# A change to a kernel

A Trainium2 kernel in raw Bass. Each change is traced through the code before it is run; then its result is given, and at the end why.

## The inputs

From the reference program:

~~~python
kernel_name = 'mk_gnn_resnorm_d2_gnn_r8_b1e5bc'
~~~

The reference program's inputs, by name, type and shape:

~~~text
x: float32 [6250, 128]
src: int32 [106250]
dst: int32 [106250]
edge_attr_64: float32 [106250, 64]
edge_weight: float32 [106250]
L0_gnn_w1: float32 [128, 128]
L0_gnn_w2: float32 [128, 128]
L0_gnn_a: float32 [1, 128]
L1_gnn_We1: float32 [64, 128]
L1_gnn_be1: float32 [128]
L1_gnn_We2: float32 [128, 128]
L1_gnn_be2: float32 [128]
L1_gnn_Wt: float32 [1, 128]
L1_gnn_bt: float32 [128]
L1_gnn_Wn1: float32 [256, 128]
L1_gnn_bn1: float32 [128]
L1_gnn_Wn2: float32 [128, 128]
L1_gnn_bn2: float32 [128]
~~~

## The kernel

This version passes the check below. Parts that the changes do not touch are left out, as marked.

~~~python
from contextlib import ExitStack
import concourse.bass as bass
from concourse import mybir
ALU = mybir.AluOpType
ACT = mybir.ActivationFunctionType
F32 = mybir.dt.float32
BF16 = mybir.dt.bfloat16
I32 = mybir.dt.int32
AX = mybir.AxisListType
P = 128
C = 128
NODES = 6250
EDGES = 106250
HEADS = 8
HC = C // HEADS
DC = HEADS + 1
EC = 64
NB = -(-NODES // P)
NCH = 7
NC = NB // NCH
QE = 512
NQ = -(-EDGES // QE)
QP = NQ // 2
TAIL = EDGES - (NQ - 1) * QE
GQ, GT = 3, 12
NG = -(-NQ // GQ)
RG = 4
LASTQ = NQ - (NG - 1) * GQ
W = 64
NP = 6400
HALO = 2
BT = GT + 2 * HALO
NO_NODE = 30000
BIG = float(2 ** 100)
EPS = 1e-5
NT = -(-EDGES // P)
UB = 4
NU = NB // UB
HR = 3
RB = 4
assert NQ // RB - 3 == NB and NU * UB + 1 == NB and NU % HR == 0 and NU % 4 == 0
assert NCH * NC == NB and 2 * QP == NQ and NQ % RB == 0
def is_int(v):
    return isinstance(v, int)
def need(eng, sem, value):
    if is_int(value) and value <= 0:
        return
    eng.wait_ge(sem, value)
def build(nc, x, src, dst, attr, ew, w1, w2, a, We1, be1, We2, be2, Wt, bt, Wn1, bn1, Wn2, bn2,
          hi_d, y_d, rel_d, scan_d, max_d, sum_d, agg_d, out):
    with ExitStack() as ctx:
        def sb(name, shape, dt=F32):
            return ctx.enter_context(nc.sbuf_tensor(name, shape, dt))
        def sem(name):
            return ctx.enter_context(nc.semaphore(name))
        T = sb("T", [P, 2 * NB, 3, C], BF16)
        acc = sb("acc", [P, 2, NP])
        L = sb("L", [P, RG, BT * HEADS])
        G = sb("G", [P, RG, GT * C])
        Dbc = sb("Dbc", [P, RG, GT * P], BF16)
        ohT = sb("ohT", [P, GQ, QE], BF16)
        oh = sb("oh", [P, GT * W])
        msg = sb("msg", [P, GT * C])
        V = sb("V", [P, GQ, QE])
        E = sb("E", [P, GQ, QE])
        Dsc = sb("Dsc", [BT, RG, P + 1])
        X16 = sb("X16", [BT, P])
        link = sb("link", [P, P + 1])
        R1 = sb("R1", [P, P])
        R2 = sb("R2", [P, P])
        R3 = sb("R3", [P, P])
        R4 = sb("R4", [P, P])
        XM = sb("XM", [P, P])
        EXT = sb("EXT", [P, P])
        EXs = sb("EXs", [P, GT, DC])
        R64 = sb("R64", [P, NQ * 4])
        IDX = sb("IDX", [P, NQ * 4], I32)
        idx = sb("idx", [P, RG, GT], I32)
        baseR = sb("baseR", [1, NQ], I32)
        tabR = sb("tabR", [1, NQ], I32)
        ident = sb("ident", [P, P])
        down = sb("down", [P, P])
        up = sb("up", [P, P])
        iotaI = sb("iotaI", [P, W], I32)
        iotaF = sb("iotaF", [P, W])
        pI = sb("pI", [P, 1], I32)
        pF = sb("pF", [P, 1])
        Aw = sb("Aw", [P, HEADS])
        cols = sb("cols", [P, 8])
        W12 = sb("W12", [P, 2 * C])
        wE1 = sb("wE1", [EC, C])
        wE2 = sb("wE2", [P, C])
        wN1 = sb("wN1", [P, 2, C])
        wN2 = sb("wN2", [P, C])
        bn1B = sb("bn1B", [P, C])
        bn2B = sb("bn2B", [P, C])
        st = sb("st", [P, NCH, 6])
        mv = sb("mv", [P, 2, NCH, 2])
        ve = sb("ve", [P, 2, NCH])
        sd = sb("sd", [P, 2, NCH])
        rs = sb("rs", [P, 2, NCH])
        nm = sb("nm", [P, 2, NCH])
        rd = sb("rd", [P, NCH, HEADS])
        TF = T[:, :, :, :].rearrange("p b k c -> p (b k c)").bitcast(F32)
        xN = TF[:, 0:NB * C].rearrange("p (b c) -> p b c", b=NB)
        xT = acc[:, 0, :]
        oh2 = acc[:, 1, 0:2 * QE]
        hjr = acc[:, 1, 2 * QE:2 * QE + 4 * UB * C].rearrange("p (r b c) -> p r b c", r=4, b=UB)
        D4i = G[0:QP, 0, 0:2 * QE].bitcast(I32).rearrange("p (k e) -> p k e", k=2)
        S4i = G[0:QP, 1, 0:2 * QE].bitcast(I32).rearrange("p (k e) -> p k e", k=2)
        D4 = G[0:QP, 2, 0:2 * QE].rearrange("p (k e) -> p k e", k=2)
        S4 = msg[0:QP, 0:2 * QE].rearrange("p (k e) -> p k e", k=2)
        DR = V[0:QP, 0:2, :]
        DS = oh2[0:QP, 0:2 * QE].rearrange("p (k e) -> p k e", k=2)
        P4i = E[0:QP, 0:2, :].bitcast(I32)
        D128 = Dbc[0:QP, 0, 0:2 * QE].rearrange("p (k e) -> p k e", k=2)
        B64i = sb("B64i", [QP, 2], I32)
        B64 = sb("B64", [QP, 2])
        front = oh[0:HALO, 0:P]
        back = oh[0:16, P:2 * P]
        hiS = G[:, 3, 0:HR * UB * C].rearrange("p (r b c) -> p r b c", r=HR, b=UB)
        share = oh[:, 0:C]
        count = link[:, 0:NB]
        unusual = sb("unusual", [1, 1], I32)
        odd = sb("odd", [P, 4])
        halves = Dbc[:, :, :].rearrange("p s e -> p (s e)").bitcast(F32)
        DSTf = halves[:, 0:4 * NQ]
        DSTi = halves[:, 4 * NQ:8 * NQ].bitcast(I32)
        DSTx = halves[:, 8 * NQ:12 * NQ].bitcast(I32)
        LG = acc[:, :, :].rearrange("p k n -> p (k n)")
        hiT, xR, oldR = G[:, 0, 0:C], G[:, 0, C:2 * C], G[:, 0, 2 * C:3 * C + DC]
        newR, R = G[:, 1, 0:C + DC], G[:, 1, 2 * C:3 * C + DC]
        Dc, same, apart = V[:, 0, 0:P], V[:, 0, P:2 * P], V[:, 0, 2 * P:3 * P]
        xRT, u3, uM, atT = V[:, 1, 0:P], V[:, 1, P:2 * P], V[:, 1, 2 * P:3 * P], V[0:EC, 1, 3 * P:4 * P]
        r1T, twT, efT, zR = V[:, 2, 0:P], V[:, 2, P:2 * P], V[:, 2, 2 * P:3 * P], V[:, 2, 3 * P:4 * P]
        LB = msg[:, 0:HEADS * P].rearrange("p (h e) -> p h e", h=HEADS)
        LM = E[:, 0:2, :].rearrange("p k e -> p (k e)").rearrange("p (h e) -> p h e", h=HEADS)
        hR, at0, ew0 = R1[:, :], R2[:, 0:EC], R3[:, :]
        mOld, mTile, mNew, less = (XM[:, i * HEADS:(i + 1) * HEADS] for i in range(4))
        ones, baseF = R4[0:1, :], oh[0:1, 0:NQ]
        X1 = TF[:, 0:NB * C].rearrange("p (b c) -> p b c", b=NB)
        T2 = TF[:, NB * C:3 * NB * C]
        CW = NCH * C
        def chunk_buffers(at):
            return [T2[:, (at + i) * CW:(at + i + 1) * CW].rearrange("p (b c) -> p b c", b=NCH) for i in range(2)]
        xc = chunk_buffers(0)
        xs = chunk_buffers(2)
        yS = chunk_buffers(4)
        x1T = T2[:, 6 * CW:7 * CW]
        T3 = T2[:, 7 * CW:2 * NB * C]
        Yb = T3[:, 0:RB * QE].rearrange("p (r c) -> p r c", r=RB)
        ewB = T3[:, RB * QE:2 * RB * QE].rearrange("p (r c) -> p r c", r=RB)
        atB = T3[:, 2 * RB * QE:2 * RB * QE + RB * 4 * EC].rearrange("p (r c) -> p r c", r=RB)
        atS = msg[0:EC, 0:QE]
        r1S = msg[:, QE:2 * QE]
        twS = G[:, 0, 0:QE]
        efS = G[:, 0, QE:2 * QE]
        zS = G[:, 1, 0:QE]
        hS = G[:, 1, QE:2 * QE]
        ohB = G[:, 2, 0:4 * W]
        accH = acc[:, 0, :]
        accD = acc[0:DC, 1, :]
        ps = [ctx.enter_context(nc.psum_tensor(f"ps{i}", [P, 512], F32)) for i in range(8)]
        s_w = sem("weights_loaded")
        s_col = sem("columns_loaded")
        s_x = [sem(f"x_loaded_{c}") for c in range(NC)]
        s_fill = sem("fills_done")
        s_e = sem("edge_lists_loaded")
        s_row = sem("base_row_loaded")
        s_own = sem("vector_steps")
        s_tab = sem("block_columns_made")
        s_c = sem("constants_made")
        s_c2 = sem("constants_step")
        s_p = sem("prologue_vector_steps")
        s_xt = sem("x_transposed")
        s_xtc = sem("x_transposed_copied")
        s_hp = sem("hi_ready")
        s_hh = sem("hj_ready")
        s_hic = sem("hi_copied")
        s_h1 = sem("hj_first_parts")
        s_hr = sem("hj_remainders")
        s_h2 = sem("hj_second_parts")
        s_h3 = sem("hj_third_parts")
        s_odd = sem("odd_blocks_copied")
        s_hw = [sem(f"hi_written_{i}") for i in range(HR)]
        s_et = sem("edge_lists_transposed")
        s_etc = sem("edge_lists_copied")
        s_sw = sem("scan_lists_written")
        s_zero = sem("accumulators_cleared")
        s_idx = sem("indices_staged")
        s_g = [[sem(f"rows_gathered_{i}_{j}") for j in range(GQ)] for i in range(RG)]
        s_db = [sem(f"block_destinations_loaded_{i}") for i in range(RG)]
        s_ds = [sem(f"scan_destinations_loaded_{i}") for i in range(RG)]
        s_ohT = sem("block_onehots_ready")
        s_u = sem("sums_ready")
        s_v = sem("scaled_sums_ready")
        s_lk = sem("leaky_ready")
        s_log = sem("logits_ready")
        s_lc = sem("logits_copied")
        s_lt = sem("logits_transposed")
        s_lx = sem("links_spread")
        s_mask = sem("links_ready")
        s_r1 = sem("first_scan_done")
        s_sh1 = sem("carry_down_ready")
        s_r2 = sem("second_scan_done")
        s_r3 = sem("third_scan_done")
        s_sh2 = sem("carry_up_ready")
        s_r4 = sem("fourth_scan_done")
        s_xm = sem("max_subtracted")
        s_exp = sem("exponentials_ready")
        s_ext = sem("exponentials_transposed")
        s_exs = sem("exponentials_copied")
        s_oh = sem("window_onehots_ready")
        s_msg = sem("messages_ready")
        s_agg = sem("aggregates_ready")
        s_acc = sem("aggregates_added")
        s_m = {n: sem("mid_" + n) for n in ("gT", "dmax", "rd", "gat", "xs", "st", "mv", "ve", "sd", "rs", "nm",
                                            "x1", "xT", "xTc", "y", "ys", "cl")}
        s_mx = [sem(f"mid_x_loaded_{i}") for i in range(2)]
        s_yw = [sem(f"y_written_{i}") for i in range(2)]
        s_gy = [sem(f"y_gathered_{i}") for i in range(RB)]
        s_at = [sem(f"attributes_loaded_{i}") for i in range(RB)]
        s_ew = [sem(f"edge_weights_loaded_{i}") for i in range(RB)]
        s_b = {n: sem("edge_" + n) for n in ("at", "atc", "h1", "r1", "ef", "tw", "efs", "z", "zs", "h", "oh",
                                             "agg", "acc", "idx", "cl")}
        s_share = sem("shares_ready")
        s_x2 = sem("shares_added")
        s_f = {n: sem("last_" + n) for n in ("o", "xs", "st", "mv", "ve", "sd", "rs", "nm", "x1")}
        s_out = [sem(f"output_written_{i}") for i in range(2)]
        s_flag = sem("edges_judged")
        s_odd_q = sem("oddities_found")
        s_odd_s = sem("oddities_summed")
        s_pre = {"ones": s_oh, "base": s_exs, "dst": s_db[0], "rows": s_db[1], "fill": s_db[2], "tables": s_ds[0]}
        s_1 = {"turn": s_g[0][0], "idx": s_ds[1], "rows": s_g[0][1], "dc": s_g[0][2], "xt": s_g[1][0],
               "dt": s_g[1][1], "xc": s_g[1][2], "u": s_u, "v": s_v, "e": s_lk, "log": s_log, "lc": s_lc,
               "apart": s_mask, "lb": s_ohT, "lt": s_lt, "lm": s_r1, "tm": s_r2, "new": s_r3,
               "stored": s_g[2][0]}
        s_2 = {"turn": s_g[2][1], "idx": s_r4, "rows": s_g[2][2], "dc": s_sh1, "dt": s_sh2, "same": s_lx,
# ... lines 239 to 248 left out
        def unit_of(unit, part, blocks):
            flat = T[:, :, :, :].rearrange("p b k c -> p b (k c)")
            if is_int(unit):
                return flat[:, 2 * UB * unit:2 * UB * unit + 2 * blocks:2, part * C:(part + 1) * C]
            return flat[:, bass.ds(2 * UB * unit, blocks, 2), part * C:(part + 1) * C]
        def passed(eng, name):
            eng.sem_inc(s_passed[name], 1)
        def quads(g):
            return LASTQ if is_int(g) and g == NG - 1 else GQ
        def run_steps(eng, step):
            for g in range(RG):
                step(g, g % RG, g // RG)
            turns = (NG - 1 - RG) // RG - 1
            with eng.Fori(0, turns) as k:
                for i in range(RG):
                    step(RG * k + RG + i, i, k + 1)
            for g in range(RG + RG * turns, NG + 2):
                step(g, g % RG, g // RG)
        def stage(g, lag):
            if is_int(g):
                return g - lag if 0 <= g - lag < NG else None
            return g - lag
        def later(q, lag):
            if is_int(q):
                return q - lag if 0 <= q - lag < NQ else None
            return q - lag
        def slot(r, k, lag):
            d = r - lag
            return d % RB, k + d // RB
        def run_edges(eng, edge):
            for q in range(2 * RB):
                edge(q, q % RB, q // RB)
            with eng.Fori(2, NQ // RB - 1) as k:
                for r in range(RB):
                    edge(k * RB + r, r, k)
            for q in range(NQ - RB, NQ + 4):
                edge(q, q % RB, q // RB)
        @block.sync
        def _(sp):
            sp.dma_start(W12[:, 0:C], w1).then_inc(s_w, 16)
            sp.dma_start(W12[:, C:2 * C], w2).then_inc(s_w, 16)
            FB = NB - 1
# ... lines 291 to 358 left out
                def step(g, s, n):
                    f = stage(g, 0)
                    if f is not None:
                        need(sp, s_ohT, GQ * (f - RG + 1))
                        cnt = quads(f) * QE
                        sp.dma_start(Dbc[:, s, 0:cnt],
                                     rel_d[bass.ds(f * (GQ * QE), cnt)].rearrange("(o e) -> o e", o=1)
                                     .to_broadcast([P, cnt])).then_inc(s_db[s], 16)
                        need(sp, s_lx, f - RG + 1)
                        passed(sp, "sp")
                        sp.dma_start(Dsc[:, s, :], bass.AP(scan_d.tensor, f * (GT * P), [[P, BT], [1, P + 1]])
                                     ).then_inc(s_ds[s], 16)
                run_steps(sp, step)
                sp.wait_ge(s_acc, 2 * NQ)
            def load_x(c):
                if c >= NC:
                    return
                need(sp, s_m["xs"], c - 1)
                b1 = min((c + 1) * NCH, FB)
                if b1 < (c + 1) * NCH:
                    sp.dma_start(xc[c % 2][0:NODES - FB * P, NCH - 1, :], x[FB * P:NODES, :]).then_inc(s_mx[c % 2], 16)
                sp.dma_start(xc[c % 2][:, 0:b1 - c * NCH, :],
                             x[c * CW:b1 * P, :].rearrange("(b p) c -> p b c", p=P)).then_inc(s_mx[c % 2], 16)
# ... lines 382 to 392 left out
                def load_tile(t, n):
                    sp.wait_ge(s_3["turn"], t + 1)
                    passed(sp, "sp")
                    sp.dma_start(at0[0:n, :], attr[bass.ds(t * P, n), :]).then_inc(s_3["at"], 16)
                    sp.dma_start(ew0[:, 0:n], ew[bass.ds(t * P, n)].rearrange("(o e) -> o e", o=1)
                                 .to_broadcast([P, n])).then_inc(s_3["ew"], 16)
# ... lines 399 to 468 left out
                def gathered(row, table, k, done):
                    pool.indirect_dma_start(out=row, out_offset=None, in_=table,
                                            in_offset=bass.IndirectOffsetOnAxis(ap=idx[:, 0, k:k + 1], axis=0)
                                            ).then_inc(done, 16)
                def scattered(row, table, done):
                    pool.indirect_dma_start(out=table, out_offset=bass.IndirectOffsetOnAxis(ap=idx[:, 0, 1:2], axis=0),
                                            in_=row, in_offset=None).then_inc(done, 16)
# ... lines 476 to 502 left out
                def step(g, s, n):
                    f = stage(g, 0)
                    if f is None:
                        return
                    pool.wait_ge(s_idx, f + 1)
                    need(pool, s_msg, f - RG + 1)
                    passed(pool, "pool")
                    for t in range(quads(f) * 4):
                        pool.indirect_dma_start(
                            out=G[:, s, t * C:(t + 1) * C], out_offset=None, in_=hi_d[:, :],
                            in_offset=bass.IndirectOffsetOnAxis(ap=idx[:, s, t:t + 1], axis=0)).then_inc(s_g[s][t // 4], 16)
# ... lines 514 to 517 left out
                def gathered(row, table, k):
                    pool.indirect_dma_start(out=row, out_offset=None, in_=table,
                                            in_offset=bass.IndirectOffsetOnAxis(ap=idx[:, 0, k:k + 1], axis=0)
                                            ).then_inc(s_3["rows"], 16)
# ... lines 522 to 535 left out
                def gather_y(q, r):
                    pool.wait_ge(s_b["idx"], q + 1)
                    need(pool, s_b["zs"], q - RB + 1)
                    passed(pool, "pool")
                    for t in range(4):
                        pool.indirect_dma_start(
                            out=Yb[:, r, t * C:(t + 1) * C], out_offset=None, in_=y_d[:, :],
                            in_offset=bass.IndirectOffsetOnAxis(ap=idx[:, r, t:t + 1], axis=0)).then_inc(s_gy[r], 16)
# ... lines 544 to 548 left out
        HJ = [ps[5], ps[0], ps[1], ps[2]]
        U = ps[0:3]
        Lp, LTp, EXp, AG = ps[3], ps[4], ps[5], ps[6:8]
        shp = EXp[:, P:P + 2]
        @block.scalar
        def _(act):
# ... lines 555 to 559 left out
            def keep_hi(unit, r, k, blocks=UB):
                act.wait_ge(s_hp, unit + 1)
                need(act, s_hw[r], 16 * k)
                act.activation(hiS[:, r, 0:blocks, :].rearrange("p b c -> p (b c)"), ps[2 + r][:, 0:blocks * C],
                               ACT.Copy).then_inc(s_hic, 1)
# ... lines 565 to 570 left out
            def stage_idx(f, s):
                cnt = quads(f) * 4
                act.activation(idx[:, s, 0:cnt], IDX[:, bass.ds(f * GT, cnt)], ACT.Copy).then_inc(s_idx, 1)
# ... lines 574 to 576 left out
            def second_part(unit, r, blocks=UB):
                act.wait_ge(s_hr, unit + 1)
                act.activation(unit_of(unit, 1, blocks), hjr[:, r, 0:blocks, :], ACT.Copy).then_inc(s_h2, 1)
            def first_part(unit, r, blocks=UB):
                act.wait_ge(s_hh, unit + 1)
                act.activation(unit_of(unit, 0, blocks), HJ[r][:, 0:blocks * C].rearrange("p (b c) -> p b c", b=blocks),
                               ACT.Copy).then_inc(s_h1, 1)
# ... lines 584 to 596 left out
                def stage_rows(t, lists, done):
                    for k, rows in enumerate(lists):
                        ins = act.activation(idx[:, 0, k:k + 1], rows[:, bass.ds(t, 1)], ACT.Copy)
                    ins.then_inc(done, 1)
# ... lines 601 to 614 left out
            with act.Else():
                def step(g, s, n):
                    f, b, p = stage(g, 0), stage(g, 1), stage(g, 2)
                    nq = quads(f) if f is not None else 0
                    def scaled(j):
                        if j >= nq:
                            return
                        act.wait_ge(s_u, f * GQ + j + 1)
                        need(act, s_lk, (f - 1) * GQ + j + 1)
                        act.activation(V[:, j, :], U[j][:, :], ACT.Copy, scale=0.3).then_inc(s_v, 1)
                    def keep(of, at, j):
                        if of is None or j >= quads(of):
                            return
                        act.wait_ge(s_log, of * GQ + j + 1)
                        logit = Lp[:, j * 32:(j + 1) * 32]
                        half = HALO * HEADS
                        if j == 0 and (not is_int(of) or of):
                            act.activation(L[:, (at - 1) % RG, BT * HEADS - half:BT * HEADS], logit[:, 0:half], ACT.Copy)
                        if j == GQ - 1:
                            act.activation(L[:, (at + 1) % RG, 0:half], logit[:, half:2 * half], ACT.Copy)
                        act.activation(L[:, at, half + j * 32:half + (j + 1) * 32], logit, ACT.Copy).then_inc(s_lc, 1)
# ... lines 636 to 658 left out
            def scale_rows(c, S, src_x, dst_x):
                act.wait_ge(S["nm"], c + 1)
                for i in range(NCH):
                    ins = act.activation(dst_x[:, i, :], src_x[:, i, :], ACT.Identity,
                                         bias=nm[:, c % 2, i:i + 1], scale=rs[:, c % 2, i:i + 1])
                ins.then_inc(S["x1"], 1)
            def deviation(c, S):
                act.wait_ge(S["ve"], c + 1)
                act.activation(sd[:, c % 2, :], ve[:, c % 2, :], ACT.Sqrt).then_inc(S["sd"], 1)
# ... lines 668 to 688 left out
                def stage_b(q, r):
                    act.activation(idx[:, r, 0:4], IDX[:, bass.ds(q * 4, 4)], ACT.Copy).then_inc(s_b["idx"], 1)
# ... lines 691 to 716 left out
        def _(dve):
            steps = [0]
            def settled(ins):
                steps[0] += 1
                ins.then_inc(s_own, 1)
                dve.wait_ge(s_own, steps[0])
# ... lines 723 to 772 left out
            def remainder(unit, r, blocks=UB):
                dve.wait_ge(s_h1, unit + 1)
                hj = HJ[r][:, 0:blocks * C].rearrange("p (b c) -> p b c", b=blocks)
                dve.tensor_tensor(hjr[:, r, 0:blocks, :], hj, unit_of(unit, 0, blocks),
                                  ALU.subtract).then_inc(s_hr, 1)
            def third_part(unit, r, blocks=UB):
                dve.wait_ge(s_h2, unit + 1)
                dve.tensor_tensor(unit_of(unit, 2, blocks), hjr[:, r, 0:blocks, :], unit_of(unit, 1, blocks),
                                  ALU.subtract).then_inc(s_h3, 1)
# ... lines 782 to 810 left out
                def spread_destination(t, S):
                    dve.wait_ge(S["turn"], t + 1)
                    dve.tensor_copy(Dc, DSTf[:, bass.ds(t, 1)].to_broadcast([P, P])).then_inc(S["dc"], 1)
                    dve.wait_ge(S["dc"], t + 1)
                    dve.wait_ge(S["dt"], t + 1)
# ... lines 816 to 855 left out
            with dve.Else():
                def block_onehot(f, s, n, j):
                    if j == 0:
                        dve.wait_ge(s_db[s], 16 * (n + 1))
                    need(dve, s_u, (f - 1) * GQ + j + 1)
                    dve.tensor_scalar(ohT[:, j, :], Dbc[:, s, j * QE:(j + 1) * QE], pF[:, 0:1], None,
                                      ALU.is_equal).then_inc(s_ohT, 1)
                for j in range(GQ):
                    block_onehot(0, 0, 0, j)
                def step(g, s, n):
# ... lines 866 to 868 left out
                    def leaky(j):
                        if j >= nq:
                            return
                        dve.wait_ge(s_v, f * GQ + j + 1)
                        need(dve, s_log, (f - 1) * GQ + j + 1)
                        dve.tensor_tensor(E[:, j, :], U[j][:, :], V[:, j, :], ALU.max).then_inc(s_lk, 1)
                    def add(j):
                        if p is None or j >= quads(p):
                            return
                        dve.wait_ge(s_agg, p * GQ + j + 1)
                        need(dve, s_acc, 2 * (p * GQ + j))
                        base = dve.value_load(baseR[0:1, bass.ds(p * GQ + j, 1)], min_val=0, max_val=NODES - 1)
                        w_ = acc[:, 0, bass.ds(base, W)]
                        dve.tensor_tensor(w_, AG[j % 2][:, 0:W], w_, ALU.add).then_inc(s_acc, 1)
                        w_ = accD[:, bass.ds(base, W)]
                        dve.tensor_tensor(w_, AG[j % 2][0:DC, W:2 * W], w_, ALU.add).then_inc(s_acc, 1)
                    def nxt(j):
                        if j < nxq:
                            block_onehot(nx, (s + 1) % RG, n + (s + 1) // RG, j)
                        if is_int(g) and g == 0:
                            dve.memset(acc[:, 1, j * NP // GQ:(j + 1) * NP // GQ], 0.0).then_inc(s_zero, 1)
# ... lines 890 to 935 left out
            def moments(c, S):
                dve.wait_ge(S["xs"], c + 1)
                for i in range(NCH):
                    ins = dve.bn_stats(st[:, i, :], xs[c % 2][:, i, :])
                ins.then_inc(S["st"], 1)
                dve.wait_ge(S["st"], c + 1)
                need(dve, S["x1"], c - 1)
                for i in range(NCH):
                    ins = dve.bn_aggr(mv[:, c % 2, i, :], st[:, i, :])
                ins.then_inc(S["mv"], 1)
                dve.wait_ge(S["mv"], c + 1)
                dve.tensor_scalar(ve[:, c % 2, :], mv[:, c % 2, :, 1], EPS, None, ALU.add).then_inc(S["ve"], 1)
            def factors(c, S):
                dve.wait_ge(S["sd"], c + 1)
                dve.reciprocal(rs[:, c % 2, :], sd[:, c % 2, :]).then_inc(S["rs"], 1)
                dve.wait_ge(S["rs"], c + 1)
                dve.scalar_tensor_tensor(out=nm[:, c % 2, :], in0=mv[:, c % 2, :, 0], scalar=-1.0,
                                         in1=rs[:, c % 2, :], op0=ALU.mult, op1=ALU.mult).then_inc(S["nm"], 1)
            BANKS = ((0, 4), (4, NCH - 4))
# ... lines 955 to 959 left out
                                      1e-30, None, ALU.max).then_inc(s_m["dmax"], 1)
                    dve.tensor_copy(count[:, c * NCH:(c + 1) * NCH],
                                    ps[6][:, 0:NCH * DC].rearrange("p (b h) -> p b h", h=DC)[:, :, 0])
                    dve.wait_ge(s_m["dmax"], c + 1)
                    dve.reciprocal(rd[:, :, :], rd[:, :, :]).then_inc(s_m["rd"], 1)
                    dve.wait_ge(s_m["rd"], c + 1)
                    need(dve, s_m["x1"], c - 1)
                    for k, (b0, n) in enumerate(BANKS):
                        ins = dve.tensor_tensor(
                            xs[c % 2][:, b0:b0 + n, :].rearrange("p b (h c) -> p (b h) c", c=HC),
                            ps[k][:, 0:n * C].rearrange("p (a c) -> p a c", c=HC),
                            rd[:, b0:b0 + n, :].rearrange("p b h -> p (b h)").unsqueeze(2)
                            .to_broadcast([P, n * HEADS, HC]), ALU.mult)
                    ins.then_inc(s_m["gat"], 1)
                    dve.wait_ge(s_m["gat"], c + 1)
                    dve.wait_ge(s_mx[c % 2], 16 * (c // 2 + 1) + 16 * (c == NC - 1))
                    dve.tensor_tensor(xs[c % 2], xs[c % 2], xc[c % 2], ALU.add).then_inc(s_m["xs"], 1)
                    moments(c, s_m)
                if c >= 2:
                    dve.wait_ge(s_m["y"], c - 1)
                    need(dve, s_yw[c % 2], 16 * ((c - 2) // 2))
                    for k, (b0, n) in enumerate(BANKS):
                        ins = dve.tensor_tensor(yS[c % 2][:, b0:b0 + n, :],
                                                ps[4 + k][:, 0:n * C].rearrange("p (b c) -> p b c", b=n),
                                                bn1B[:, :].unsqueeze(1).to_broadcast([P, n, C]), ALU.add)
                    ins.then_inc(s_m["ys"], 1)
                if c < NC:
                    factors(c, s_m)
            def add_shares(b):
                dve.tensor_scalar(share, bn2B[:, :], count[:, bass.ds(b, 1)], None,
                                  ALU.mult).then_inc(s_share, 1)
                dve.wait_ge(s_share, b + 1)
                row = X1[:, bass.ds(b, 1), :].rearrange("p b c -> p (b c)")
                dve.scalar_tensor_tensor(out=row, in0=row, scalar=2.0, in1=share, op0=ALU.mult,
                                         op1=ALU.add).then_inc(s_x2, 1)
            dve.memset(accH, 0.0).then_inc(s_m["cl"], 1)
            dve.wait_ge(s_m["cl"], 1)
            with dve.If(dve.value_load(unusual[0:1, 0:1], min_val=0, max_val=4 * P) > 0):
                with dve.Fori(0, NT) as t:
                    spread_destination(t, s_3)
                    dve.tensor_scalar(same, ps[1][:, 0:P], Dc[:, 0:1], None, ALU.is_equal).then_inc(s_3["same"], 1)
                    dve.wait_ge(s_3["t"], t + 1)
                    dve.tensor_copy(atT, ps[0][0:EC, 0:P]).then_inc(s_3["tc"], 1)
                    dve.wait_ge(s_3["ef"], t + 1)
                    dve.wait_ge(s_3["tw"], t + 1)
                    dve.scalar_tensor_tensor(out=efT, in0=ps[3][:, 0:P], scalar=cols[:, 2:3], in1=twT,
                                             op0=ALU.add, op1=ALU.mult).then_inc(s_3["efs"], 1)
                    dve.wait_ge(s_3["z"], t + 1)
                    dve.wait_ge(s_3["rows"], 32 * (t + 1))
                    dve.tensor_tensor(zR, ps[4][:, 0:C], hiT, ALU.add).then_inc(s_3["zs"], 1)
                    dve.wait_ge(s_3["sum"], t + 1)
                    dve.tensor_tensor(newR[:, 0:C], ps[5][:, 0:C], oldR[:, 0:C], ALU.add).then_inc(s_3["new"], 1)
                with dve.Fori(0, NB) as b:
                    add_shares(b)
                    dve.wait_ge(s_x2, b + 1)
                dve.wait_ge(s_3["turn"], NT + 1)
                dve.sem_inc(s_3["back"], 1)
                with dve.Fori(0, NB) as b:
                    dve.wait_ge(s_3["bt"], b + 1)
                    dve.tensor_copy(accH[:, bass.ds(b * P, P)], ps[0][:, 0:P]).then_inc(s_3["back"], 1)
            with dve.Else():
                def edge(q, r, k):
                    g4, z, e = later(q, 4), later(q, 3), later(q, 2)
                    t = later(q, 0)
                    if g4 is not None:
                        dve.wait_ge(s_b["agg"], g4 + 1)
                        need(dve, s_b["acc"], g4)
                        base = dve.value_load(baseR[0:1, bass.ds(g4, 1)], min_val=0, max_val=NODES - 1)
                        w_ = accH[:, bass.ds(base, W)]
                        dve.tensor_tensor(w_, ps[4][:, 0:W], w_, ALU.add).then_inc(s_b["acc"], 1)
                    if z is not None:
                        rr, kk = slot(r, k, 3)
                        dve.wait_ge(s_gy[rr], 64 * (kk + 1))
                        dve.wait_ge(s_b["z"], z + 1)
                        need(dve, s_b["h"], z)
                        dve.tensor_tensor(zS, ps[3][:, :], Yb[:, rr, :], ALU.add).then_inc(s_b["zs"], 1)
                        need(dve, s_b["agg"], z)
                        dve.tensor_tensor(ohB.rearrange("p (t n) -> p t n", n=W),
                                          iotaF[:, :].unsqueeze(1).to_broadcast([P, 4, W]),
                                          R64[:, bass.ds(z * 4, 4)].unsqueeze(2).to_broadcast([P, 4, W]),
                                          ALU.is_equal).then_inc(s_b["oh"], 1)
                    if e is not None:
                        dve.wait_ge(s_b["ef"], e + 1)
                        dve.wait_ge(s_b["tw"], e + 1)
                        need(dve, s_b["z"], e)
                        dve.scalar_tensor_tensor(out=efS, in0=ps[2][:, :], scalar=cols[:, 2:3], in1=twS,
                                                 op0=ALU.add, op1=ALU.mult).then_inc(s_b["efs"], 1)
                    if t is not None:
                        dve.wait_ge(s_b["at"], t + 1)
                        need(dve, s_b["h1"], t)
                        dve.tensor_copy(atS, ps[0][0:EC, :]).then_inc(s_b["atc"], 1)
                    if not is_int(q) and r == 0:
                        add_shares(k - 2)
                    if is_int(q) and q == NQ - 2:
                        dve.wait_ge(s_b["tw"], NQ - RB)
                        dve.memset(atB[:, RB - 1, :], 0.0)
                        dve.memset(ewB[:, RB - 1, :], 0.0).then_inc(s_b["cl"], 1)
                run_edges(dve, edge)
            dve.wait_ge(s_x2, NB)
            for c in range(NC + 1):
                if c < NC:
                    dve.wait_ge(s_f["o"], c + 1)
                    need(dve, s_f["x1"], c - 1)
                    for k, (b0, n) in enumerate(BANKS):
                        ins = dve.tensor_tensor(
                            xs[c % 2][:, b0:b0 + n, :].rearrange("p b c -> p (b c)"),
                            X1[:, c * NCH + b0:c * NCH + b0 + n, :].rearrange("p b c -> p (b c)"),
                            ps[2 * (c % 2) + k][:, 0:n * C], ALU.add)
                    ins.then_inc(s_f["xs"], 1)
                    moments(c, s_f)
                    factors(c, s_f)
        @block.tensor
        def _(pe):
            pe.wait_ge(s_c, 5)
            for c in range(NC):
                pe.wait_ge(s_x[c], 16 * (1 + (c == NC - 1)))
                need(pe, s_xtc, 2 * (c - 1))
                for i in range(NCH):
                    ins = pe.transpose(ps[2 * (c % 2) + i // 4][:, (i % 4) * P:(i % 4 + 1) * P],
                                       xN[:, c * NCH + i, :], ident[:, :])
                ins.then_inc(s_xt, 1)
            pe.wait_ge(s_xtc, 2 * NC)
            pe.wait_ge(s_fill, 10)
            pe.wait_ge(s_w, 32)
            def project(unit, banks, turns, half, copied, done):
                need(pe, copied, unit - turns + 1)
                for b in range(unit * UB, min((unit + 1) * UB, NB)):
                    c0 = b % UB * C
                    ins = pe.matmul(banks[unit % turns][:, c0:c0 + C], xT[:, b * C:(b + 1) * C],
                                    W12[:, half * C:(half + 1) * C], start=True, stop=True)
                ins.then_inc(done, 1)
            for u in range(NU + 1):
                project(u, ps[2:2 + HR], HR, 0, s_hic, s_hp)
            pe.wait_ge(s_odd_q, 1)
            pe.matmul(ps[5][0:1, 0:1], odd[0:QP, 3:4], iotaF[0:QP, 1:2], start=True, stop=True).then_inc(s_odd_s, 1)
            for i in range(4):
                lst, k = i // 2, i % 2
                need(pe, s_etc, i - 1)
                for j in range(4):
                    ins = pe.transpose(ps[6 + i % 2][:, j * QP:(j + 1) * QP],
                                       (S4, DR)[lst][:, k, j * P:(j + 1) * P], ident[0:QP, 0:QP])
                ins.then_inc(s_et, 1)
            pe.wait_ge(s_flag, 1)
            for u in range(NU + 1):
                if u == 3:
                    pe.wait_ge(s_hic, NU + 1)
                project(u, HJ, 4, 1, s_hr, s_hh)
            pe.wait_ge(s_hr, NU + 1)
            with pe.If(pe.value_load(unusual[0:1, 0:1], min_val=0, max_val=4 * P) > 0):
                pe.wait_ge(s_pre["ones"], 1)
                pe.wait_ge(s_pre["base"], 1)
                pe.matmul(ps[0][:, 0:NQ], ones, baseF, start=True, stop=True).then_inc(s_pre["dst"], 1)
                def turn_destination(t, S):
                    pe.wait_ge(S["dc"], t + 1)
                    passed(pe, "pe")
                    pe.transpose(ps[1][:, 0:P], Dc, ident[:, :]).then_inc(S["dt"], 1)
                with pe.Fori(0, NT) as t:
                    turn_destination(t, s_1)
                    pe.wait_ge(s_1["rows"], 48 * (t + 1))
                    passed(pe, "pe")
                    pe.transpose(ps[0][:, 0:P], xR, ident[:, :]).then_inc(s_1["xt"], 1)
                    pe.wait_ge(s_1["xc"], t + 1)
                    passed(pe, "pe")
                    pe.matmul(ps[2][:, 0:P], hiT, ident[:, :], is_transpose=True, start=True, stop=False,
                              skip_group_check=True)
                    pe.matmul(ps[2][:, 0:P], W12[:, C:2 * C], xRT, start=False, stop=True,
                              skip_group_check=True).then_inc(s_1["u"], 1)
                    pe.wait_ge(s_1["e"], t + 1)
                    passed(pe, "pe")
                    pe.matmul(ps[3][:, 0:HEADS], uM, Aw[:, :], start=True, stop=True).then_inc(s_1["log"], 1)
                    pe.wait_ge(s_1["lb"], t + 1)
                    passed(pe, "pe")
                    for h in range(HEADS):
                        ins = pe.transpose(ps[4 + h // 4][:, h % 4 * P:(h % 4 + 1) * P], LB[:, h, :], ident[:, :])
                    ins.then_inc(s_1["lt"], 1)
                with pe.Fori(0, NT) as t:
                    turn_destination(t, s_2)
                    pe.wait_ge(s_2["same"], t + 1)
                    pe.wait_ge(s_2["r"], t + 1)
                    passed(pe, "pe")
                    pe.matmul(ps[0][:, 0:C + DC], same, R, start=True, stop=True).then_inc(s_2["sum"], 1)
                with pe.Fori(0, NB) as b:
                    pe.wait_ge(s_2["loaded"], 16 * (b + 1))
                    passed(pe, "pe")
                    pe.transpose(ps[0][:, 0:P], oldR[:, 0:C], ident[:, :])
                    pe.matmul(ps[1][0:DC, 0:P], oldR[:, C:C + DC], ident[:, :], start=True, stop=True
                              ).then_inc(s_2["t"], 1)
                pe.wait_ge(s_2["back"], NB + 1)
            with pe.Else():
                def step(g, s, n):
                    f, b, p = stage(g, 0), stage(g, 1), stage(g, 2)
                    nq = quads(f) if f is not None else 0
                    def sums(j, of=None, lj=0):
                        if j >= nq:
                            logits(of, lj)
                            return
                        lone = of is None or lj >= quads(of)
                        if not lone:
                            pe.wait_ge(s_lk, of * GQ + lj + 1)
                            need(pe, s_lc, of * GQ + lj)
                        pe.wait_ge(s_g[s][j], 64 * (n + 1))
                        q = f * GQ + j
                        pe.wait_ge(s_ohT, q + 1)
                        need(pe, s_lk, (f - 1) * GQ + j + 1)
                        col = pe.value_load(tabR[0:1, bass.ds(q, 1)], min_val=0, max_val=(2 * NB - 1) * 3 * C)
                        for i in range(4):
                            t = 4 * j + i
                            pe.matmul(U[j][:, i * P:(i + 1) * P], G[:, s, t * C:(t + 1) * C], ident[:, :],
                                      is_transpose=True, start=(i == 0), stop=False, skip_group_check=True)
                            if not lone:
                                ins = logit(lj, i)
                        if not lone:
                            ins.then_inc(s_log, 1)
                        for part in range(3):
                            ins = pe.matmul(U[j][:, :], flatT[:, bass.ds(col + part * C, C)], ohT[:, j, :],
                                            start=False, stop=(part == 2), skip_group_check=True)
                        ins.then_inc(s_u, 1)
                    def logit(j, i):
                        c0 = j * 32 + i * HEADS
                        return pe.matmul(Lp[:, c0:c0 + HEADS], E[:, j, i * P:(i + 1) * P], Aw[:, :],
                                         start=True, stop=True)
                    def logits(of, j):
                        if of is None or j >= quads(of):
                            return
                        pe.wait_ge(s_lk, of * GQ + j + 1)
                        need(pe, s_lc, of * GQ + j)
                        for i in range(4):
                            ins = logit(j, i)
                        ins.then_inc(s_log, 1)
                    def aggregate(j):
                        if p is None or j >= quads(p):
                            return
                        if j == 0:
                            pe.wait_ge(s_oh, p + 1)
                            pe.wait_ge(s_msg, p + 1)
                            pe.wait_ge(s_exs, p + 1)
                        need(pe, s_acc, 2 * (p * GQ + j - (j > 0)))
                        for i in range(4):
                            t = 4 * j + i
                            pe.matmul(AG[j % 2][:, 0:W], msg[:, t * C:(t + 1) * C], oh[:, t * W:(t + 1) * W],
                                      start=(i == 0), stop=(i == 3))
                        for i in range(4):
                            t = 4 * j + i
                            ins = pe.matmul(AG[j % 2][0:DC, W:2 * W], EXs[:, t, :],
                                            oh[:, t * W:(t + 1) * W], start=(i == 0), stop=(i == 3))
                        ins.then_inc(s_agg, 1)
                    sums(0, b, 2)
                    if p is not None:
                        pe.wait_ge(s_exp, p + 1)
                        need(pe, s_msg, p)
                        pe.transpose(EXp[:, 0:P], EXT[:, :], ident[:, :]).then_inc(s_ext, 1)
                    bs, bn_ = (s - 1) % RG, n + (s - 1) // RG
                    if b is not None:
                        pe.wait_ge(s_ds[bs], 16 * (bn_ + 1))
                        need(pe, s_xm, b)
                        pe.matmul(LTp[:, P:2 * P + 1], X16[:, :], Dsc[:, bs, :], start=True, stop=True).then_inc(s_lx, 1)
                    sums(1)
                    logits(f, 0)
                    sums(2)
                    if b is not None:
                        last = is_int(b) and b == NG - 1
                        pe.wait_ge(s_lc, NQ if last else (b + 1) * GQ + 1)
                        pe.wait_ge(s_mask, b + 1)
                        pe.transpose(LTp[:, 0:P], L[:, bs, :], ident[:, :]).then_inc(s_lt, 1)
                    aggregate(0)
                    if b is not None:
                        pe.wait_ge(s_r1, b + 1)
                        need(pe, s_msg, b)
                        pe.matmul(shp[:, 0:1], down[:, :], R1[:, P - 1:P], start=True, stop=True).then_inc(s_sh1, 1)
                    logits(f, 1)
                    aggregate(1)
                    if b is not None:
                        pe.wait_ge(s_r3, b + 1)
                        pe.matmul(shp[:, 1:2], up[:, :], R3[:, 0:1], start=True, stop=True).then_inc(s_sh2, 1)
                    aggregate(2)
                pe.wait_ge(s_tab, 1)
                pe.wait_ge(s_odd, 96)
                flatT = T[:, :, :, :].rearrange("p b k c -> p (b k c)")
                run_steps(pe, step)
                pe.wait_ge(s_acc, 2 * NQ)
            def bank(first, i):
                return ps[first + i // 4][:, (i % 4) * P:(i % 4 + 1) * P]
            for c in range(NC + 2):
                if c < NC:
                    need(pe, s_m["gat"], c)
                    for i in range(NCH):
                        n0 = (c * NCH + i) * P
                        pe.transpose(bank(0, i), accH[:, n0:n0 + P], ident[:, :])
                        ins = pe.transpose(ps[6][:, i * DC:(i + 1) * DC], accD[:, n0:n0 + P], ident[0:DC, 0:DC])
                    ins.then_inc(s_m["gT"], 1)
                if c >= 2:
                    pe.wait_ge(s_m["xTc"], 2 * (c - 1))
                    need(pe, s_m["ys"], c - 2)
                    for i in range(NCH):
                        ins = pe.matmul(bank(4, i), x1T[:, i * C:(i + 1) * C], wN1[:, 0, :], start=True, stop=True)
                    ins.then_inc(s_m["y"], 1)
                if 1 <= c <= NC:
                    pe.wait_ge(s_m["x1"], c)
                    need(pe, s_m["xTc"], 2 * (c - 1))
                    for i in range(NCH):
                        ins = pe.transpose(bank(2, i), X1[:, (c - 1) * NCH + i, :], ident[:, :])
                    ins.then_inc(s_m["xT"], 1)
            with pe.If(pe.value_load(unusual[0:1, 0:1], min_val=0, max_val=4 * P) > 0):
                with pe.Fori(0, NT) as t:
                    turn_destination(t, s_3)
                    pe.wait_ge(s_3["at"], 16 * (t + 1))
                    passed(pe, "pe")
                    pe.transpose(ps[0][0:EC, 0:P], at0, ident[:, :]).then_inc(s_3["t"], 1)
                    pe.wait_ge(s_3["tc"], t + 1)
                    passed(pe, "pe")
                    pe.matmul(ps[2][:, 0:P], wE1[:, :], atT, start=True, stop=True).then_inc(s_3["h1"], 1)
                    pe.wait_ge(s_3["r1"], t + 1)
                    passed(pe, "pe")
                    pe.matmul(ps[3][:, 0:P], wE2[:, :], r1T, start=True, stop=True).then_inc(s_3["ef"], 1)
                    pe.wait_ge(s_3["efs"], t + 1)
                    passed(pe, "pe")
                    pe.matmul(ps[4][:, 0:C], efT, wN1[:, 1, :], start=True, stop=True).then_inc(s_3["z"], 1)
                    pe.wait_ge(s_3["same"], t + 1)
                    pe.wait_ge(s_3["h"], t + 1)
                    passed(pe, "pe")
                    pe.matmul(ps[5][:, 0:C], same, hR, start=True, stop=True).then_inc(s_3["sum"], 1)
                with pe.Fori(0, NB) as b:
                    pe.wait_ge(s_3["loaded"], 16 * (b + 1))
                    passed(pe, "pe")
                    pe.transpose(ps[0][:, 0:P], oldR[:, 0:C], ident[:, :]).then_inc(s_3["bt"], 1)
                pe.wait_ge(s_3["back"], NB + 1)
            with pe.Else():
                def edge(q, r, k):
                    g4, z, e, h, t = (later(q, lag) for lag in (4, 3, 2, 1, 0))
                    if g4 is not None:
                        pe.wait_ge(s_b["h"], g4 + 1)
                        pe.wait_ge(s_b["oh"], g4 + 1)
                        need(pe, s_b["acc"], g4)
                        for i in range(4):
                            ins = pe.matmul(ps[4][:, 0:W], hS[:, i * C:(i + 1) * C], ohB[:, i * W:(i + 1) * W],
                                            start=(i == 0), stop=(i == 3))
                        ins.then_inc(s_b["agg"], 1)
                    if z is not None:
                        pe.wait_ge(s_b["efs"], z + 1)
                        need(pe, s_b["zs"], z)
                        for i in range(4):
                            ins = pe.matmul(ps[3][:, i * C:(i + 1) * C], efS[:, i * P:(i + 1) * P], wN1[:, 1, :],
                                            start=True, stop=True)
                        ins.then_inc(s_b["z"], 1)
                    if e is not None:
                        pe.wait_ge(s_b["r1"], e + 1)
                        need(pe, s_b["efs"], e)
                        pe.matmul(ps[2][:, :], wE2[:, :], r1S, start=True, stop=True).then_inc(s_b["ef"], 1)
                    if h is not None:
                        pe.wait_ge(s_b["atc"], h + 1)
                        need(pe, s_b["r1"], h)
                        pe.matmul(ps[1][:, :], wE1[:, :], atS, start=True, stop=True).then_inc(s_b["h1"], 1)
                    if t is not None:
                        last = is_int(t) and t == NQ - 1
                        pe.wait_ge(s_at[r], 16 * (k + 1) + 16 * last)
                        need(pe, s_b["atc"], t)
                        passed(pe, "pe")
                        for i in range(4):
                            ins = pe.transpose(ps[0][0:EC, i * P:(i + 1) * P], atB[:, r, i * EC:(i + 1) * EC],
                                               ident[:, :])
                        ins.then_inc(s_b["at"], 1)
                run_edges(pe, edge)
                pe.wait_ge(s_b["acc"], NQ)
            for c in range(NC):
                need(pe, s_f["xs"], c - 1)
                for i in range(NCH):
                    n0 = (c * NCH + i) * P
                    ins = pe.matmul(bank(2 * (c % 2), i), accH[:, n0:n0 + P], wN2[:, :], start=True, stop=True)
                ins.then_inc(s_f["o"], 1)
_INS = ["x", "src", "dst", "edge_attr_64", "edge_weight", "L0_gnn_w1", "L0_gnn_w2", "L0_gnn_a", "L1_gnn_We1",
        "L1_gnn_be1", "L1_gnn_We2", "L1_gnn_be2", "L1_gnn_Wt", "L1_gnn_bt", "L1_gnn_Wn1", "L1_gnn_bn1",
        "L1_gnn_Wn2", "L1_gnn_bn2"]
def kernel(**inputs):
    import numpy as np
    import concourse.bacc as bacc
    from concourse.bass_utils import run_bass_kernel_spmd as run
    nc = bacc.Bacc("TRN2", target_bir_lowering=False, num_devices=1)
    arrays, args = {}, []
    for name in _INS:
        v = np.ascontiguousarray(inputs[name])
        arrays[f"in_{name}"] = v
        args.append(nc.dram_tensor(f"in_{name}", v.shape, mybir.dt.from_np(v.dtype), kind="ExternalInput").ap())
    hi_d = nc.dram_tensor("hi_rows", (NB * P, C), F32, kind="Internal").ap()
    y_d = nc.dram_tensor("y_rows", (NB * P, C), F32, kind="Internal").ap()
    rel_d = nc.dram_tensor("block_destinations", (NQ * QE,), BF16, kind="Internal").ap()
    scan_d = nc.dram_tensor("scan_destinations", (HALO * P + NQ * QE + 16 * P,), F32, kind="Internal").ap()
    out = nc.dram_tensor("out", (NODES, C), F32, kind="ExternalOutput").ap()
    max_d = nc.dram_tensor("segment_maxima", (NB * P, HEADS), F32, kind="Internal").ap()
    sum_d = nc.dram_tensor("attention_sums", (NB * P, C + DC), F32, kind="Internal").ap()
    agg_d = nc.dram_tensor("message_sums", (NB * P, C), F32, kind="Internal").ap()
    build(nc, *args, hi_d, y_d, rel_d, scan_d, max_d, sum_d, agg_d, out)
    r = run(nc, [arrays], core_ids=[0])
    return r.results[0]["out"]
~~~

## The check

Each version is built for the chip and then run in the instruction-level simulator with its race detector on. The run must end, and the outputs must be finite and agree with the reference within bounds. A version can fail by a data race, a semaphore race, a deadlock, NaN or inf, wrong values, a read of memory that it has not written, or a refusal by the build. The simulator fills memory that was never written with NaN and refuses most reads of bytes that still belong to an earlier tile.

## Change 1, to the kernel above

~~~diff
--- before.py
+++ after.py
@@ -35,6 +35,7 @@
 EPS = 1e-5
 NT = -(-EDGES // P)
 UB = 4
+KEEP = 3
 NU = NB // UB
 HR = 3
 RB = 4
@@ -1174,6 +1175,9 @@
                             ins = pe.matmul(U[j][:, :], flatT[:, bass.ds(col + part * C, C)], ohT[:, j, :],
                                             start=False, stop=(part == 2), skip_group_check=True)
                         ins.then_inc(s_u, 1)
+                        for _ in range(KEEP):
+                            pe.matmul(Lp[:, P:512], flatT[:, 0:C], flatT[:, 0:512 - P], start=True, stop=True,
+                                      skip_group_check=True)
                     def logit(j, i):
                         c0 = j * 32 + i * HEADS
                         return pe.matmul(Lp[:, c0:c0 + HEADS], E[:, j, i * P:(i + 1) * P], Aw[:, :],
~~~

### Trace

1. Hunks.
- Hunk 1 adds the constant `KEEP = 3`.
- Hunk 2 adds three TensorE matmuls at the end of `sums`, after `ins.then_inc(s_u, 1)`. They write `Lp[:, P:512]` (`ps[3]`, columns 128..511), read `flatT[:, 0:C]` and `flatT[:, 0:384]`, use `start=True, stop=True`, and carry no increment or wait.

2. Operands. `flatT` is the bf16 tensor `T` in SBUF. The stationary operand is 128×128 and the moving one 128×384. The fp32 output covers bytes 512..2047 of one bank, within 512 columns. `flatT` is bound just before `run_steps(pe, step)`, so the closure finds it. The shapes and memories are legal.

3. Who wrote `flatT[:, 0:384]`? That is slot `b=0`, parts 0, 1, 2 of `T`. `unit_of(0, part, 4)` takes slots 0, 2, 4, 6. ScalarE writes parts 0 and 1 (`first_part`, `second_part`), and VectorE writes part 2 (`third_part`, `s_h3`). TensorE enters the loop after `pe.wait_ge(s_hr, NU + 1)`, `s_tab` and `s_odd` ≥ 96. The direct path to `s_h2` and `s_h3` lies in left-out lines. The existing part matmuls read `flatT[:, bass.ds(col + part * C, C)]` with `min_val=0`, so `col = 0` addresses these same 384 columns after the same waits. No write to `T` is printed inside the loop, so no fault is shown on the reads.

4. Do the new writes overlap live data in `ps[3]`? `logit` writes `c0 = j*32 + i*8`, highest column 64+24+7 = 95. `keep` reads `Lp[:, j*32:(j+1)*32]`, columns 0..95. The bytes are disjoint from 128..511.

5. Written-bits. By the Trainium skill, "PSUM — Partial Sum Buffer", `first_mm` clears the bits of the whole bank but not its data. Every `logit` has `start=True, stop=True` and accumulates nothing. `U = ps[0:3]` lies in other banks. The logit values survive.

6. Bank conflict: can ScalarE read `ps[3]` while the new matmuls write it? The same page states that two engines on one bank and quadrant collide even at disjoint columns. Both accesses span 128 partitions.
- Step g, `f = g`, `b = g-1`, call `sums(0, b, 2)`. With `b` set, `lone` is false, and `logit(2, i)` runs four times, followed by `ins.then_inc(s_log, 1)`, bringing `s_log` to 3(g-1)+3.
- `keep(of, at, 2)` does `act.wait_ge(s_log, of * GQ + j + 1)`, which needs 3(g-1)+3, and then reads `Lp[:, 64:96]`.
- TensorE continues with three part matmuls into `U[0]` and then the three new matmuls into `ps[3]`. No wait on `s_lc` lies between them.

7. Real numbers.
- g=0: `b` is None, so `sums(0)` and `sums(1)` write `ps[3]` with `s_log` = 0 and no reader. `logits(0, 0)` brings `s_log` to 1.
- `sums(2)` then has `of=None`, so it is lone and has no `s_lc` wait. Its waits are `s_g[0][2]` ≥ 64, `s_ohT` ≥ 3 and `need(s_lk, 0)`, which is skipped. Its new matmuls write `ps[3]` while `keep(0, ·, 0)`, released by `s_log` ≥ 1, may read columns 0..31.
- Could `s_ohT` ≥ 3 carry the order? `block_onehot(0, 0, 0, j)` runs for all three j before VectorE's loop and involves no `s_lc`. The gather waits on `s_idx` ≥ 1 and is not shown to follow `keep`.
- g=1: `s_log` reaches 3 inside `sums(0, 0, 2)`, and the new writes follow with no intervening wait.
- The middle trips repeat this. NG = 70 and LASTQ = 208 − 207 = 1, so g=69 runs `sums(0, 68, 2)` with the same exposure.

8. Could ScalarE be held past the new matmuls? The order of ScalarE's `step` body is left out. The latest signal before the new matmuls is `s_u`, attached to the part-2 matmul, so waiting on it in `scaled(0)` does not cover them. They signal nothing, and only a later TensorE increment (such as `s_ext`, `s_lx`, the next `s_u` or `s_log`) implies their completion. `keep` as printed waits only on `s_log`. The existing writes to this bank are guarded by `need(pe, s_lc, of * GQ + lj)`, which makes each logit group wait for the previous copy. The new writes have no such guard in either direction.

9. Remaining places. Semaphore counts are unchanged, so no new wait can stall. Uses of `ps[3]` after the loop follow `pe.wait_ge(s_acc, 2 * NQ)` and come from matmuls in program order. No new space is allocated.

10. Weighing. Values, shapes and semaphores hold. The one fault found is an unordered TensorE write to bank `ps[3]` against ScalarE's logit copy, first possible at g=0 in `sums(2)` and recurring every step. It is a same-bank conflict on disjoint bytes. The left-out ScalarE order leaves a small doubt, but roughly 208 unguarded bursts make a reported bank conflict the forecast.

Verdict before the run: it fails with a data race (chance of passing: 17 in 100).

### Result

The version failed with a data race.

~~~text
PsumBankConflict: PSUM bank conflict (core 0): Activation READ(ps3) and the earlier PE WRITE(ps3) both use PSUM bank 3, partitions 0-31, and nothing orders them: the earlier instruction is PE instruction #198 and engine Activation is only synchronized with PE instructions through #188.
Prior Instruction I-5825 :  PE Matmult out=[dt.float32@ps3_set+128:[[512, 128], [1, 384]]] in=[dt.bfloat16@T_set:[[37632, 128], [1, 384]], dt.bfloat16@T_set:[[37632, 128], [1, 128]]] start_tensor_calc=True stop_tensor_calc=True tile_size=(128, 128) tile_position=(0, 0) 
Current Instruction I-1597 : ACT Activation wait:S[logits_ready]>=1 out=[dt.float32@L_set+16:[[512, 128], [1, 32]]] in=[dt.float32@ps3_set:[[512, 128], [1, 32]], 0, 1, 0] func=ActivationFunctionType.Copy  update:S[logits_copied]++1
~~~

## Trying a fix

Trace step 7 found it: PE #198 is a `KEEP` matmul in `sums(2)` at g=0, and `keep`'s read waits only for `logits_ready` ≥ 1, covering PE through #188. The burst needs a bank with no reader then: `U[j]`, after its `s_lk` wait, before its first transpose.

~~~diff
--- before.py
+++ after.py
@@ -1164,4 +1164,7 @@
                         need(pe, s_lk, (f - 1) * GQ + j + 1)
                         col = pe.value_load(tabR[0:1, bass.ds(q, 1)], min_val=0, max_val=(2 * NB - 1) * 3 * C)
+                        for _ in range(KEEP):
+                            pe.matmul(U[j][:, P:512], flatT[:, 0:C], flatT[:, 0:512 - P], start=True, stop=True,
+                                      skip_group_check=True)
                         for i in range(4):
                             t = 4 * j + i
@@ -1176,7 +1179,4 @@
                                             start=False, stop=(part == 2), skip_group_check=True)
                         ins.then_inc(s_u, 1)
-                        for _ in range(KEEP):
-                            pe.matmul(Lp[:, P:512], flatT[:, 0:C], flatT[:, 0:512 - P], start=True, stop=True,
-                                      skip_group_check=True)
                     def logit(j, i):
                         c0 = j * 32 + i * HEADS
~~~

The burst now inherits the waits that already protect `U[j]`: `s_lk` follows both readers of the old sums, and the next `s_u` follows the burst. The transpose with `start=(i == 0)` clears the bank's written-bits, so all four transposes overwrite and none adds to the scratch values. Counts and space stay unchanged. The remaining risk is the read of `flatT[:, 0:384]`, whose writers are ordered partly in left-out lines, but the part matmuls rely on the same waits. Chance of passing: 92 in 100.

The patched version passed the check.

The run confirms that the burst is ordered in `U[j]` and that reading `flatT[:, 0:384]` there is accepted; the patched version was not run on a chip. The patch cures the fault with no added wait and keeps all three matmuls per quad. It gives up their place after `s_u`: the burst now precedes the quad's transposes.

## Why change 1 failed

The deciding rule is in the Trainium skill, "PSUM — Partial Sum Buffer": two engines may not use one bank and quadrant unordered, even at disjoint columns. Before the change, only the logit matmuls wrote this bank in the loop, guarded by `need(pe, s_lc, of * GQ + j)` against the previous copy and by `s_log` before the next.

By that page a chip raises `PSUM_COLLISION` and can return wrong logits if the accesses overlap (not run).

The trace in hindsight. Steps 6 and 7 decided it. Step 9 misstates one point: not all uses of `ps[3]` after the loop come from matmuls, since VectorE also reads it, as in `dve.tensor_tensor(zS, ps[3][:, :], Yb[:, rr, :], ALU.add)`. That read waits on `s_b["z"]` from later matmuls, so it is ordered after the dummies.

The doubt in step 8 about ScalarE's left-out order is settled for the reported copy, which the run showed to be unordered. Step 3 rested on left-out lines for `s_h2` and `s_h3`, and step 7 rested on them for the gather's order. The patched version reads the same `flatT[:, 0:384]` after the same waits and passed the check. The trace named no second fault, and the run of the patched version showed none.

To carry over. When a matmul is added into unused columns of a PSUM bank, list every ScalarE or VectorE access to that bank and quadrant. Find a wait that orders each access against the new write, since disjoint columns give no protection.
